# A change to a kernel

A Trainium2 kernel in raw Bass. Each change is traced through the code before it is run; then its result is given, and at the end why.

## The inputs

From the reference program:

~~~python
kernel_name = 'mk_perceiver_d4_seqx_r8_5e0c7f'
~~~

The reference program's inputs, by name, type and shape:

~~~text
x: float32 [128, 32, 128]
ctx_2048: float32 [128, 257, 256]
mask_BxS2_if0: int32 [128, 257]
L0_xattn_W_in: float32 [128, 128]
L0_xattn_b_in: float32 [128]
L0_xattn_g_res: float32 [128]
L0_xattn_g_init: float32 [256]
L0_attn_Wq: float32 [128, 128]
L0_attn_Wk: float32 [128, 32]
L0_attn_Wv: float32 [128, 32]
L0_attn_Wo: float32 [128, 128]
L0_ffn_w_q: float32 [128, 2048]
L0_ffn_bn_gamma: float32 [2048]
L0_ffn_bn_beta: float32 [2048]
L0_ffn_keys: float32 [8, 32, 2, 128]
L0_ffn_down_embed: float32 [1024, 128]
L0_ffn_up_embed: float32 [1024, 128]
L1_xattn_w_qkv: float32 [384, 128]
L1_xattn_w_proj: float32 [128, 128]
L1_xattn_b_proj: float32 [128]
L1_attn_W_in: float32 [128, 512]
L1_attn_conv_w: float32 [256, 1, 4]
L1_attn_W_x: float32 [256, 32]
L1_attn_W_dt: float32 [16, 256]
L1_attn_b_dt: float32 [256]
L1_attn_W_Bp: float32 [16, 256]
L1_attn_D_param: float32 [256]
L1_attn_W_out: float32 [256, 128]
L1_ffn_W_fc: float32 [512, 128]
L1_ffn_ln_w: float32 [512]
L1_ffn_ln_b: float32 [512]
L1_ffn_W_proj: float32 [128, 512]
L2_xattn_Wq: float32 [128, 1024]
L2_xattn_Wkv: float32 [256, 2048]
L2_xattn_null_kv: float32 [2, 64]
L2_xattn_Wout: float32 [1024, 128]
L2_xattn_ln_scale: float32 [128]
L2_xattn_ln_bias: float32 [128]
L2_attn_Wq: float32 [128, 128]
L2_attn_bq: float32 [128]
L2_attn_Wk: float32 [128, 128]
L2_attn_bk: float32 [128]
L2_attn_Wv: float32 [128, 128]
L2_attn_bv: float32 [128]
L2_attn_temperature: float32 [16, 1, 1]
L2_ffn_w1: float32 [512, 128]
L2_ffn_b1: float32 [512]
L2_ffn_w2: float32 [128, 512]
L2_ffn_b2: float32 [128]
L3_xattn_W_in: float32 [128, 128]
L3_xattn_b_in: float32 [128]
L3_xattn_g_res: float32 [128]
L3_xattn_g_init: float32 [256]
L3_attn_Wf: float32 [128, 1, 1]
L3_attn_Wi: float32 [128, 1, 1]
L3_attn_Wh: float32 [128, 1, 1]
L3_ffn_W_lin: float32 [128, 128]
L3_ffn_b_lin: float32 [128]
L3_ffn_gate_w: float32 [8, 128]
L3_ffn_left: float32 [8, 128, 4]
L3_ffn_right: float32 [8, 4, 128]
~~~

## The kernel

This version passes the check below. Parts that the changes do not touch are left out, as marked.

~~~python
from contextlib import ExitStack
import concourse.bass as bass
import numpy as np
from concourse import mybir
F32 = mybir.dt.float32
BF16 = mybir.dt.bfloat16
I32 = mybir.dt.int32
U32 = mybir.dt.uint32
ALU = mybir.AluOpType
ACT = mybir.ActivationFunctionType
X = mybir.AxisListType.X
XY = mybir.AxisListType.XY
ds = bass.ds
B, SEQ, D = 128, 32, 128
CTX, CD = 257, 256
P = 128
BT = P // SEQ
TILES = B * SEQ // P
HEADS = 16
G = 4
LN_EPS = 1e-5
CONST_WIDTHS = dict(ident=P, group=G, head4=G, head=HEADS, mod4=G, quad=G, sel=SEQ, band=SEQ, rope=4 * SEQ, decay=P, iota8=8)
# ... lines 23 to 26 left out
def constants():
    p = np.arange(P)
    c = {}
    c["ident"] = np.eye(P)
# ... lines 31 to 46 left out
    lag = np.where((k >= j) & (k // SEQ == j // SEQ), k - j, 0)
    c["decay"] = np.where((k >= j) & (k // SEQ == j // SEQ), np.exp(np.float64(logp)) * np.exp(-np.float64(dt) * lag), 0.0)
    c["iota8"] = np.broadcast_to(np.arange(8), (P, 8))
    return np.concatenate([c[n].astype(np.float32) for n in CONST_WIDTHS], axis=1)
class Core:
    def __init__(self, nc, dram, ctx):
        self.nc, self.dram, self.sems = nc, dram, []
# ... lines 54 to 57 left out
        self.ones = ctx.enter_context(nc.sbuf_tensor("ones", [P, P], F32))
        self.eps = ctx.enter_context(nc.sbuf_tensor("eps", [P, 1], F32))
        self.half = ctx.enter_context(nc.sbuf_tensor("minus_half", [P, 1], F32))
        self.psum = ctx.enter_context(nc.psum_tensor("psum", [P, 8, 512], F32))
    def c(self, name):
        return self.const[:, CONST_AT[name]:CONST_AT[name] + CONST_WIDTHS[name]]
    def sem(self, name):
        handle = self.nc.alloc_semaphore(name=name)
        self.sems.append(handle)
        return handle
# ... lines 68 to 71 left out
class Front:
    def __init__(self, core, stage, name, S, bank, transposed=True, rms=False, pack=1):
        nc = core.nc
        self.core, self.nc, self.S, self.bank, self.rms, self.pack = core, nc, S, bank, rms, pack
        sb = lambda n, w: stage.enter_context(nc.sbuf_tensor(f"{name}_front_{n}_sb", [P, S, w], F32))
        self.stats, self.mv, self.var, self.rstd = sb("stats", 6), sb("mv", 2), sb("var", 2), sb("rstd", 1)
        self.xn = sb("xn", D)
        if transposed:
            self.xnT = sb("xnT", P)
# ... lines 81 to 87 stand in the diff
            self.nc.vector.bn_stats(self.stats[:, s, :], self.core.x[:, ds(n + s, 1), :])
        dve.drain()
        for s in self.streams(only):
            self.nc.vector.bn_aggr(self.mv[:, s, :], self.stats[:, s, :]).then_inc(self.moments, 1)
    def pool_rstd(self, pool, n, only=None):
        streams = self.streams(only)
        lo, hi, count = streams[0], streams[-1] + 1, len(streams)
        var = self.mv[:, lo:hi, 1:2]
        column = lambda k: self.var[:, lo:hi, k:k + 1]
        spread_s = lambda t: t[:, :].rearrange("p (s a) -> p s a", a=1).to_broadcast([P, count, 1])
        eps, half = spread_s(self.core.eps), spread_s(self.core.half)
        pool.wait_ge(self.moments, n + hi)
        self.nc.gpsimd.tensor_tensor(column(0), var, eps, ALU.add)
        if self.rms:
            pool.drain()
            self.nc.gpsimd.tensor_tensor(column(1), column(0), eps, ALU.mult)
# ... lines 104 to 107 left out
    def dve_normalise(self, dve, n, only=None):
        for s in self.streams(only):
            dve.wait_ge(self.rstd_done, n + s + 1)
            self.nc.vector.tensor_scalar(self.xn[:, s, :], self.core.x[:, ds(n + s, 1), :], self.mv[:, s, 0:1],
                                         self.rstd[:, s, :], ALU.subtract, ALU.mult).then_inc(self.normed, 1)
    def pe_transpose(self, pe, n, only=None):
        for s in self.streams(only):
            pe.wait_ge(self.normed, n + s + 1)
            self.nc.tensor.transpose(self.bank(s)[:, 0:P], self.xn[:, s, :],
                                     self.core.c("ident")).then_inc(self.turned, 1)
    def act_copy(self, act, n, only=None):
        for s in self.streams(only)[::self.pack]:
            act.wait_ge(self.turned, n + s + self.pack)
            src = self.core.psum[:, s // self.pack, 0:self.pack * P] if self.pack > 1 else self.bank(s)[:, 0:P]
            self.nc.scalar.copy(self.xnT[:, s:s + self.pack, :],
                                src.rearrange("p (s w) -> p s w", w=P)).then_inc(self.xnT_done, self.pack)
def load(eng, items, sem):
    for dst, src in items:
        eng.dma_start(dst, src).then_inc(sem, 16)
    return 16 * len(items)
def add_to_x(core, t, update):
    return core.nc.vector.tensor_tensor(core.x[:, ds(t, 1), :], core.x[:, ds(t, 1), :], update, ALU.add)
def over_steps(eng, steps, step):
    with eng.Fori(0, steps - 1) as it:
        step(it, True)
    step(steps - 1, False)
def pipelined(eng, width, first, behind, step):
    valid = lambda t: lambda lag: 0 <= t - lag < TILES
    for t in range(first, width):
        step(t, t % width, valid(t))
    with eng.Fori(1, TILES // width - 1) as it:
        for j in range(width):
            step(it * width + j, j, lambda lag: True)
    for t in range(TILES - width, TILES + behind):
        step(t, t % width, valid(t))
def start(core):
    nc, dram = core.nc, core.dram
    LOADS = 4
    with ExitStack() as st:
        sb = lambda n, shape, dt=F32: st.enter_context(nc.sbuf_tensor(f"start_{n}", shape, dt))
# ... lines 148 to 162 left out
        const_in, x_in, lens_in, plug_out, plug_in = (
            core.sem(n) for n in ("const_in", "x_in", "lens_in", "plug_out", "plug_in"))
        plug_done, pos_done, pick_done, scanned, mat_done = (
            core.sem(n) for n in ("plug_done", "pos_done", "pick_done", "scanned", "mat_done"))
        ctx_in = [core.sem(f"ctx_in{q}") for q in range(LOADS)]
        squared, summed_part, summed, rs_done = (core.sem(n) for n in (
            "ctx_squared", "ctx_summed_part", "ctx_summed", "ctx_rs"))
        scratch = nc.dram_tensor("plug_scratch", (B, SEQ), F32).ap()
        block = st.enter_context(nc.Block())
        @block.sync
        def _(sp):
# ... lines 174 to 180 left out
            sp.dma_start(plug_all[:, :], flat.to_broadcast([P, B * SEQ])).then_inc(plug_in, 16)
        @block.gpsimd
        def _(pool):
            pool.wait_ge(const_in, 16)
            nc.gpsimd.memset(core.ones[:, :], 1.0)
            nc.gpsimd.memset(core.half[:, :], -0.5)
            nc.gpsimd.memset(core.eps[:, :], LN_EPS)
# ... lines 188 to 194 left out
        def _(act):
            part = TILES // LOADS
            for q in range(LOADS):
                for b in range(BT):
                    first = q * part * BT + b
# ... lines 200 to 209 left out
        def _(dve):
# ... lines 211 to 221 left out
            then_wait(nc.vector.tensor_reduce(bound[:, :], hit[:, :, :], X, ALU.max))
# ... lines 223 to 231 left out
            then_wait(nc.vector.tensor_scalar(plug_all[:, :], plug_all[:, :], rowpos[:, :], None, ALU.is_equal))
# ... lines 233 to 252 left out
        def _(pe):
            pe.wait_ge(pick_done, 1)
            pe.wait_ge(const_in, 16)
            for q in range(TILES * P // 512):
                nc.tensor.matmul(core.psum[:, q, :], core.c("decay"),
                                 pick[:, :, :, :].rearrange("p t b s -> p (t b s)")[:, q * 512:q * 512 + 512],
                                 start=True, stop=True).then_inc(scanned, 1)
def depool_cross(core, name):
    nc, dram = core.nc, core.dram
    S, PACK = 8, 4
    with ExitStack() as st:
        sb = lambda n, shape, dt=F32: st.enter_context(nc.sbuf_tensor(f"{name}_{n}", shape, dt))
# ... lines 265 to 271 left out
        front = Front(core, st, name, S, lambda s: core.psum[:, s // PACK, s % PACK * P:s % PACK * P + P], rms=True,
                      pack=PACK)
        out = lambda u: core.psum[:, 2 + u, :].rearrange("p (s d) -> p s d", d=D)
        w_in, w_done, copied, patch_done, x_b_done, out_done, added = (core.sem(f"{name}_{n}") for n in (
            "w_in", "w_done", "copied", "patch_done", "x_b_done", "out_done", "added"))
        block = st.enter_context(nc.Block())
        U = S // PACK
        @block.sync
        def _(sp):
            load(sp, [(w[:, :], dram[f"{name}_W_in_T"]), (g_res[:, :], dram[f"{name}_g_res"]),
                      (b_in[:, :], dram[f"{name}_b_in"].to_broadcast([P, D])),
                      (g_init[:, :], dram[f"{name}_g_init"][:, 0:D].to_broadcast([P, D]))], w_in)
        @block.gpsimd
        def _(pool):
# ... lines 286 to 288 left out
            def step(it, more):
# ... lines 290 to 293 left out
                for u in range(U):
                    pool.wait_ge(added, it * U + u + 1)
# ... lines 296 to 302 left out
        def _(act):
            with act.Fori(0, TILES // S) as it:
                for u in range(U):
                    act.wait_ge(out_done, it * U + u + 1)
                    nc.scalar.copy(mat[:, 4 * u:4 * u + 4, :], core.depool[:, ds(it * S + 4 * u, PACK), :]).then_inc(copied, 1)
                front.act_copy(act, it * S)
        @block.vector
        def _(dve):
            dve.wait_ge(w_in, 64)
            nc.vector.tensor_scalar(w[:, :], w[:, :], g_res[:, :], None, ALU.mult).then_inc(w_done, 1)
            def step(it, more):
                if more:
                    front.dve_moments(dve, (it + 1) * S)
                    dve.wait_ge(front.turned, (it + 1) * S)
# ... lines 317 to 346 left out
def rotary_attention(core, name):
    nc, dram = core.nc, core.dram
    W = 4
    with ExitStack() as st:
        sb = lambda n, shape, dt=F32: st.enter_context(nc.sbuf_tensor(f"{name}_{n}", shape, dt))
# ... lines 352 to 361 left out
        total = sb("total", [P, W, HEADS])
        probT = sb("probT", [P, W, BT, P])
        mixT = sb("mixT", [G * 8, W, G, P])
        bank_a = lambda s: core.psum[:, 2 * s, :]
        bank_b = lambda s: core.psum[:, 2 * s + 1, :]
        front = Front(core, st, name, W, bank_a)
# ... lines 368 to 371 left out
        block = st.enter_context(nc.Block())
        @block.sync
        def _(sp):
            load(sp, [(w_qk[:, :, :], dram[f"{name}_Wqk"]), (w_o[:, :, :], dram[f"{name}_Wo"])], w_in)
            sp.wait_ge(zeroed, 1)
            load(sp, [(w_v[:, g, 8 * g:8 * g + 8], dram[f"{name}_Wv"][:, 8 * g:8 * g + 8]) for g in range(G)], w_in)
        @block.gpsimd
        def _(pool):
# ... lines 380 to 385 left out
            def normalise(t, s):
                pool.wait_ge(summed, t + 1)
                nc.gpsimd.tensor_tensor(prob[:, s, :, :], prob[:, s, :, :], per_row(total[:, s, :]),
                                        ALU.mult).then_inc(normal, 1)
            def step(t, j, live):
                if live(3):
                    normalise(t - 3, (j - 3) % W)
                if live(-1):
                    front.pool_rstd(pool, t + 1 - (j + 1) % W, only=(j + 1) % W)
                if live(1):
                    mask(t - 1, (j - 1) % W)
# ... lines 397 to 399 left out
        def _(act):
            def turn_copy(t, s):
                act.wait_ge(turned, t + 1)
                nc.scalar.copy(probT[:, s, :, :], bank_a(s).rearrange("p (b w) -> p b w", b=BT)).then_inc(probT_done, 1)
            def exp(t, s):
                act.wait_ge(shifted, t + 1)
                nc.scalar.activation(prob[:, s, :, :], prob[:, s, :, :], ACT.Exp).then_inc(exped, 1)
# ... lines 407 to 426 left out
        def _(dve):
# ... lines 428 to 433 left out
            def turn_pairs(t, s):
                dve.wait_ge(projected, t + 1)
                pairs, waves = bank_b(s).rearrange("p (a f w) -> p a f w", a=2, f=2), rope.rearrange("p (a f) w -> p a f w", a=2)
                for part in range(2):
                    one = pairs[:, :, part, :].rearrange("p a (b w) -> p a b w", b=BT)
                    made = prod[:, s, :, :].rearrange("p a (b w) -> p a b w", b=BT) if part else one
# ... lines 440 to 474 left out
        def _(pe):
# ... lines 476 to 490 left out
            def turn(t, s):
                pe.wait_ge(normal, t + 1)
                for b in range(BT):
                    last = nc.tensor.transpose(bank_a(s)[:, b * P:(b + 1) * P],
                                               prob[:, s, b * G:(b + 1) * G, :].rearrange("p g k -> p (g k)"), core.c("ident"))
                last.then_inc(turned, 1)
# ... lines 497 to 503 left out
            def out(t, s):
                pe.wait_ge(mixT_done, t + 1)
                for h in range(G):
                    last = nc.tensor.matmul(bank_a(s)[:, 0:D], mixT[:, s, h, :], w_o[:, h, :], start=(h == 0), stop=(h == G - 1))
                last.then_inc(out_done, 1)
# ... lines 509 to 524 left out
def product_key_experts(core, name):
    nc, dram = core.nc, core.dram
    H, K, TOP, KG = 8, 32, 8, 16
    E = K * K
    with ExitStack() as outer:
        keep = lambda n, shape, dt=F32: outer.enter_context(nc.sbuf_tensor(f"{name}_{n}", shape, dt))
# ... lines 531 to 536 left out
        S, RING = 2, 4
        sb = keep
# ... lines 539 to 541 left out
        best = sb("best", [P, S, H, TOP])
        shift = sb("shift", [P, H, TOP])
        total = sb("total", [P, S, H])
# ... lines 545 to 548 left out
        weight = sb("weight", [P, E])
# ... lines 550 to 558 left out
        front = Front(core, outer, f"{name}2", S, lambda s: core.psum[:, 7, 0:P])
# ... lines 560 to 563 left out
        block = outer.enter_context(nc.Block())
# ... lines 565 to 635 left out
        def _(dve):
# ... lines 637 to 665 left out
            def weigh(t, s):
                dve.wait_ge(used, (t + 1) * H + RING)
                nc.vector.scalar_tensor_tensor(weight[:, :], value[:, s, :], 0.5, pair(2 * s), ALU.mult,
                                               ALU.mult).then_inc(mixed, 1)
# ... lines 670 to 760 left out
def query_keys(core, name, w_sim, b_sim, down, up, experts_in):
    nc, dram = core.nc, core.dram
    S, KG, K = 4, 16, 32
    TOKENS = B * SEQ
    with ExitStack() as st:
        sb = lambda n, shape, dt=F32: st.enter_context(nc.sbuf_tensor(f"{name}_keys_{n}", shape, dt))
# ... lines 767 to 781 left out
        front = Front(core, st, f"{name}1", S, None, transposed=False)
# ... lines 783 to 787 left out
        block = st.enter_context(nc.Block())
        @block.sync
        def _(sp):
            load(sp, [(w_q[:, :], dram[f"{name}_w_q"]), (w_qT[:, :, :], dram[f"{name}_w_q_T"]),
                      (keys[:, :, :], dram[f"{name}_keys"]), (gamma[:, :], dram[f"{name}_gamma"]),
                      (beta[:, :], dram[f"{name}_beta"])], wq_in)
            load(sp, [(down[:, :], dram[f"{name}_down_T"]), (up[:, :, :], dram[f"{name}_up"])], experts_in)
        @block.gpsimd
        def _(pool):
            nc.gpsimd.memset(zeros[:, :], 0.0).then_inc(zeroed, 1)
            nc.gpsimd.memset(halves[:, :], -0.5)
            with pool.Fori(0, TILES // S) as it:
                front.pool_rstd(pool, it * S)
            pool.wait_ge(var_done, 1)
            nc.gpsimd.tensor_tensor(rstd[:, :], var[:, :], halves[:, :], ALU.pow).then_inc(rstd_q, 1)
# ... lines 803 to 848 left out
            nc.tensor.transpose(core.psum[0:1, 0, 0:D], mean[:, :], core.c("ident")).then_inc(row_made, 1)
# ... lines 850 to 871 left out
def context_attention(core, name):
    nc, dram = core.nc, core.dram
    KEYS = CTX + SEQ
    scale = 8 ** -0.5
    with ExitStack() as outer:
        keep = lambda n, shape, dt=F32: outer.enter_context(nc.sbuf_tensor(f"{name}_{n}", shape, dt))
# ... lines 878 to 883 left out
        w_in, v_sent = core.sem(f"{name}_w_in"), core.sem(f"{name}_v_sent")
# ... lines 885 to 892 left out
        total = keep("total", [P, 2, G])
# ... lines 894 to 912 left out
        block = outer.enter_context(nc.Block())
# ... lines 914 to 920 left out
        def behind(t, b, before):
# ... lines 922 to 955 left out
        def _(pool):
# ... lines 957 to 970 left out
            def copy_end(t, b):
                ones = core.ones[:, 0:KEYS - 2 * P].rearrange("p (g w) -> p g w", g=1).to_broadcast([P, G, KEYS - 2 * P])
# ... lines 973 to 987 left out
        def _(act):
            def exps(t, b):
                for g in range(G):
                    act.wait_ge(maxed, (t * BT + b) * G + g + 1)
                    ins = nc.scalar.activation(prob[:, b % 2, g, :], scores(g), ACT.Exp, bias=nmax[:, b % 2, g:g + 1],
                                               accum_out=total[:, b % 2, g:g + 1])
# ... lines 994 to 1043 left out
        def _(pe):
            def score(t, b):
                pe.wait_ge(k_in[b], (t + 1) * 16)
                pe.wait_ge(prepared, t * BT + b + 1)
                for g in range(G):
                    rows = slice(32 * g, 32 * g + 32)
# ... lines 1050 to 1052 left out
            def turn(t, b):
# ... lines 1054 to 1111 left out
def own_qkv(core, name, qT, kT, v, v_rows, v_sent, scale, w_in, w_proj, b_proj):
    nc, dram = core.nc, core.dram
    S, U = 8, 2
    with ExitStack() as st:
        w = st.enter_context(nc.sbuf_tensor(f"{name}_w", [D, 3 * D], F32))
        front = Front(core, st, name, S, lambda s: core.psum[:, s // 4, s % 4 * P:s % 4 * P + P], pack=4)
        made, q_done, kv_done = (core.sem(f"{name}_own_{n}") for n in ("made", "q_done", "kv_done"))
        block = st.enter_context(nc.Block())
        @block.sync
        def _(sp):
            load(sp, [(w[:, :], dram[f"{name}_w_qkv_T"]), (w_proj[:, :], dram[f"{name}_w_proj_T"]),
                      (b_proj[:, :], dram[f"{name}_b_proj"])], w_in)
            for k in range(TILES // 4):
                sp.wait_ge(kv_done, k + 1)
                sp.dma_start(v_rows.rearrange("(t b) n w -> (b n) t w", b=BT)[:, 4 * k:4 * k + 4, :],
                             v[:, 4 * k:4 * k + 4, :]).then_inc(v_sent, 16)
        @block.gpsimd
        def _(pool):
            with pool.Fori(0, TILES // S) as it:
                front.pool_rstd(pool, it * S)
        tiles = lambda t: t.rearrange("p (t w) -> p t w", w=P)
        @block.scalar
        def _(act):
            with act.Fori(0, TILES // S) as it:
                front.act_copy(act, it * S)
                for u in range(U):
                    act.wait_ge(made, it * U + u + 1)
                    nc.scalar.activation(qT[:, ds(it * S + 4 * u, 4), :], tiles(core.psum[:, 2 + u, :]), ACT.Copy,
                                         scale=scale).then_inc(q_done, 1)
        @block.vector
        def _(dve):
            with dve.Fori(0, TILES // S) as it:
                front.dve_moments(dve, it * S)
                front.dve_normalise(dve, it * S)
                for u in range(U):
                    dve.wait_ge(made, it * U + u + 1)
                    nc.vector.tensor_copy(kT[:, ds(it * S + 4 * u, 4), :], tiles(core.psum[:, 4 + u, :]))
                    nc.vector.tensor_copy(v[:, ds(it * S + 4 * u, 4), :], tiles(core.psum[:, 6 + u, :])).then_inc(kv_done, 1)
        @block.tensor
        def _(pe):
            pe.wait_ge(w_in, 48)
            pe.sem_inc(q_done, U)
            with pe.Fori(0, TILES // S) as it:
                front.pe_transpose(pe, it * S)
                for u in range(U):
                    xnT = front.xnT[:, 4 * u:4 * u + 4, :].rearrange("p s w -> p (s w)")
# ... lines 1158 to 1165 left out
def gated_scan(core, name):
    nc, dram = core.nc, core.dram
    W, C, N, R = 4, 2, 512, 16
    STEPS = TILES // W
    TAPS = 4
    TOP = 1.0
    with ExitStack() as st:
        sb = lambda n, shape, dt=F32: st.enter_context(nc.sbuf_tensor(f"{name}_{n}", shape, dt))
        w_in = sb("w_in", [D, 2 * C, P])
# ... lines 1175 to 1188 left out
        xnT = sb("xnT", [D, 2, N])
        x_bank, low_bank = core.psum[:, 0, :], core.psum[:, 1, :]
        u_bank, z_bank, dt_bank = (lambda c, k=k: core.psum[:, k + c, :] for k in (2, 4, 6))
        front = Front(core, st, name, W, lambda s: x_bank[:, s * P:(s + 1) * P], transposed=False)
# ... lines 1193 to 1196 left out
        block = st.enter_context(nc.Block())
# ... lines 1198 to 1222 left out
        def _(act):
            def turn_copy(t):
                act.wait_ge(front.turned, (t + 1) * W)
                nc.scalar.copy(xnT[:, t % 2, :], x_bank).then_inc(front.xnT_done, 1)
# ... lines 1227 to 1242 left out
            def gates(t):
# ... lines 1244 to 1288 left out
            def add(t):
                dve.wait_ge(out_done, t + 1)
                x = core.x[:, t * W:(t + 1) * W, :]
                nc.vector.tensor_tensor(x, x, x_bank.rearrange("p (t w) -> p t w", w=D), ALU.add).then_inc(added, 1)
# ... lines 1293 to 1307 left out
        def _(pe):
# ... lines 1309 to 1314 left out
            def turn(t):
                if t >= 1:
                    pe.wait_ge(front.xnT_done, t)
                if t >= 5:
                    pe.wait_ge(added, t - 4)
                front.pe_transpose(pe, t * W)
# ... lines 1321 to 1330 left out
            def gate(t):
                for c in range(C):
                    nc.tensor.matmul(z_bank(c), w_in[:, C + c, :], xnT[:, t % 2, :], start=True, stop=True).then_inc(z_made, 1)
            def widen(t):
# ... lines 1335 to 1340 left out
                for c in range(C):
                    rows = slice(32 * c, 32 * c + 32)
                    nc.tensor.matmul(dt_bank(c), w_low[rows, :], low[rows, t % 2, :], start=True, stop=True).then_inc(dt_made, 1)
                for c in range(C):
                    rows = slice(64 + 32 * c, 96 + 32 * c)
# ... lines 1346 to 1374 left out
def ternary_ffn(core, name):
    nc, dram = core.nc, core.dram
    S, H = 4, 512
    C = H // P
    with ExitStack() as st:
        sb = lambda n, shape, dt=F32: st.enter_context(nc.sbuf_tensor(f"{name}_{n}", shape, dt))
# ... lines 1381 to 1392 left out
        bank_a = lambda s: core.psum[:, 2 * s, :]
        bank_b = lambda s: core.psum[:, 2 * s + 1, :]
        front = Front(core, st, name, S, bank_a)
# ... lines 1396 to 1399 left out
        block = st.enter_context(nc.Block())
        @block.sync
        def _(sp):
            load(sp, [(w_fc[:, :], dram[f"{name}_W_fc_T"]), (w_proj[:, :, :], dram[f"{name}_W_proj_T"]),
                      (ln_w[:, :], dram[f"{name}_ln_w"]), (ln_b[:, :], dram[f"{name}_ln_b"])], w_in)
# ... lines 1405 to 1506 left out
def wide_context_attention(core, name):
    with ExitStack() as outer:
        keep = lambda n, shape, dt=F32: outer.enter_context(core.nc.sbuf_tensor(f"{name}_{n}", shape, dt))
# ... lines 1510 to 1513 left out
        xnT = keep("xnT", [D, TILES, P])
# ... lines 1515 to 1519 left out
def fold_weights(core, name, m_h, u_h, w_null, v_null, last_rows):
    nc, dram = core.nc, core.dram
    F = 64
    with ExitStack() as st:
        sb = lambda n, shape, dt=F32: st.enter_context(nc.sbuf_tensor(f"{name}_{n}", shape, dt))
# ... lines 1525 to 1528 left out
        rows = sb("rows", [B, HEADS, D])
# ... lines 1530 to 1532 left out
        block = st.enter_context(nc.Block())
# ... lines 1534 to 1555 left out
        def _(dve):
# ... lines 1557 to 1559 left out
            for s in range(2):
                for g in range(2):
                    first = (8 * s + 4 * g) * HEADS + 8 * g + 4 * s
# ... lines 1563 to 1605 left out
    S, U = 8, 2
    with ExitStack() as st:
        front = Front(core, st, name, S, lambda s: core.psum[:, s // 4, s % 4 * P:s % 4 * P + P], transposed=False, pack=4)
        null_made = core.sem(f"{name}_null_tok_made")
        NULL = core.psum[:, 2, :]
        block = st.enter_context(nc.Block())
        @block.gpsimd
        def _(pool):
            with pool.Fori(0, TILES // S) as it:
                front.pool_rstd(pool, it * S)
        @block.scalar
        def _(act):
            with act.Fori(0, TILES // S) as it:
                for u in range(U):
                    act.wait_ge(front.turned, it * S + 4 * u + 4)
                    nc.scalar.copy(xnT[:, ds(it * S + 4 * u, 4), :],
                                   core.psum[:, u, :].rearrange("p (s w) -> p s w", w=P)).then_inc(front.xnT_done, 4)
            act.wait_ge(null_made, 1)
            nc.scalar.copy(null_tok[:, :, :, :], NULL.rearrange("p (t j c) -> p t j c", t=TILES, j=G))
        @block.vector
        def _(dve):
            with dve.Fori(0, TILES // S) as it:
                front.dve_moments(dve, it * S)
                dve.wait_ge(front.xnT_done, it * S + S)
                front.dve_normalise(dve, it * S)
# ... lines 1631 to 1640 left out
def wide_attention(core, name, st, m_h, u_h, v_null, last_rows, xnT, null_tok):
    nc, dram = core.nc, core.dram
    KEYS = CTX + 1
# ... lines 1644 to 1646 left out
    sb = lambda n, shape, dt=F32: st.enter_context(nc.sbuf_tensor(f"{name}_{n}", shape, dt))
# ... lines 1648 to 1654 left out
    total = sb("total", [P, 2, 2])
# ... lines 1656 to 1670 left out
     lastT_done, mixed, mix_out, tail_in, out_done, z_copied, z_done, z_used) = (core.sem(f"{name}_{n}") for n in (
         "ln_in", "zeroed", "q_made", "q_out", "null_first", "null_rest", "scored", "maxed", "exped",
         "scaled", "turned", "probT_done", "lastT_done", "mixed", "mix_out", "tail_in", "out_done", "z_copied",
         "z_done", "z_used"))
    block = st.enter_context(nc.Block())
# ... lines 1676 to 1884 left out
                nc.tensor.transpose(TURNED_TAIL, tail[:, s, :], core.c("ident")).then_inc(turned, 1)
# ... lines 1886 to 1913 left out
def folded_attention(core, name):
    nc, dram = core.nc, core.dram
    W, S = 4, 4
    CH = S * BT
    STEPS = TILES // S
    with ExitStack() as st:
        sb = lambda n, shape, dt=F32: st.enter_context(nc.sbuf_tensor(f"{name}_{n}", shape, dt))
# ... lines 1921 to 1929 left out
        rows = sb("rows", [P, 2, 3, CH, SEQ])
# ... lines 1931 to 1936 left out
        total = sb("total", [P, W, HEADS])
# ... lines 1938 to 1940 left out
        bank_a = lambda s: core.psum[:, 2 * s, :]
        bank_b = lambda s: core.psum[:, 2 * s + 1, :]
        front = Front(core, st, name, W, bank_a)
# ... lines 1944 to 1947 left out
        rows_in, stored, res_stored = ([core.sem(f"{name}_{n}{i}") for i in range(2)] for n in ("rows_in", "stored", "res_stored"))
        block = st.enter_context(nc.Block())
# ... lines 1950 to 2018 left out
            def step(t, j, live):
                if live(1):
                    share_out(t - 1, (j - 1) % W)
                if live(-2):
                    mask(t + 2, (j + 2) % (2 * S), lambda lag: live(lag - 2))
# ... lines 2024 to 2028 left out
        def _(act):
            def turn_copy(t, j, live):
                front.act_copy(act, t - j, only=j)
# ... lines 2032 to 2039 left out
            def exp(t, s):
                act.wait_ge(shifted, t + 1)
                nc.scalar.activation(prob[:, s, :, :], bank_b(s).rearrange("p (a w) -> p a w", w=SEQ),
                                     ACT.Exp).then_inc(exped, 1)
# ... lines 2044 to 2047 left out
            def step(t, j, live):
                if live(-1):
                    spread_q(t + 1, (j + 1) % (2 * S), lambda lag: live(lag - 1))
                if live(3):
                    keep(t - 3, (j - 3) % W)
                if live(0):
                    exp(t, j % W)
# ... lines 2055 to 2098 left out
        def _(pe):
# ... lines 2100 to 2118 left out
            def turn(t, s, live):
# ... lines 2120 to 2134 left out
            def step(t, j, live):
                if live(0):
                    score(t, j, live)
                    turn(t, j, live)
                if live(3):
                    mix(t - 3, (j - 3) % W)
# ... lines 2141 to 2144 left out
def quantised_ffn(core, name):
    nc, dram = core.nc, core.dram
    S, H = 4, 512
    C = H // P
    ROUND = 1.5 * 2.0 ** 23
    with ExitStack() as st:
        sb = lambda n, shape, dt=F32: st.enter_context(nc.sbuf_tensor(f"{name}_{n}", shape, dt))
# ... lines 2152 to 2161 left out
        xn = sb("xn_all", [P, TILES, D])
# ... lines 2163 to 2171 left out
        bank_a = lambda s: core.psum[:, 2 * s, :]
        bank_b = lambda s: core.psum[:, 2 * s + 1, :]
        front = Front(core, st, name, S, bank_a, transposed=False)
# ... lines 2175 to 2178 left out
        block = st.enter_context(nc.Block())
        @block.sync
        def _(sp):
            load(sp, [(w1[:, :], dram[f"{name}_w1_T"]), (w2[:, :, :], dram[f"{name}_w2_T"]),
                      (b12[:, 0:H], dram[f"{name}_b1"].to_broadcast([3, H])),
                      (b12[:, H:H + D], dram[f"{name}_b2"].to_broadcast([3, D]))], w_in)
# ... lines 2185 to 2195 left out
        def _(act):
            with act.Fori(0, TILES // S) as it:
                n = it * S
                for s in range(S):
                    act.wait_ge(turned, n + s + 1)
                    nc.scalar.copy(qT[:, s, 0, :], bank_a(s)[:, 0:P]).then_inc(qT_done, 1)
# ... lines 2202 to 2205 left out
            with act.Fori(0, TILES // S) as it:
                n = it * S
                for s in range(S):
                    act.wait_ge(turned2, n + s + 1)
                    nc.scalar.copy(qT[:, s, :, :], bank_a(s).rearrange("p (c w) -> p c w", c=C)).then_inc(hT_done, 1)
        @block.vector
        def _(dve):
# ... lines 2213 to 2247 left out
                nc.vector.tensor_scalar(b_parts[:, i, :], b_parts[:, i, :], core.c("ident")[0:3, i:i + 1], None, ALU.mult)
# ... lines 2249 to 2254 left out
            def round_x(n):
# ... lines 2256 to 2259 left out
                for s in range(S):
                    nc.vector.tensor_scalar(q[:, s, 0:D], xn[:, ds(n + s, 1), :], ROUND, None,
                                            ALU.subtract).then_inc(x_rounded, 1)
            def first_layer(it, more):
                n = it * S
                if more:
                    dve.drain()
                    dve.wait_ge(turned, n + S)
# ... lines 2268 to 2276 left out
            nc.vector.tensor_reduce(peaks[:, 3:4], peak_h[:, :], X, ALU.max).then_inc(peaks_h, 1)
# ... lines 2278 to 2280 left out
            def round_h(n):
# ... lines 2282 to 2285 left out
                for s in range(S):
                    nc.vector.tensor_scalar(q[:, s, :], h[:, ds(n + s, 1), :], ROUND, None,
                                            ALU.subtract).then_inc(h_rounded, 1)
            def second_layer(it, more):
# ... lines 2290 to 2294 left out
                for s in range(S):
                    dve.wait_ge(out_done, n + s + 1)
                    nc.vector.scalar_tensor_tensor(core.x[:, ds(n + s, 1), :], bank_b(s)[:, 0:D], scale[:, 1:2],
                                                   core.x[:, ds(n + s, 1), :], ALU.mult, ALU.add).then_inc(added, 1)
# ... lines 2299 to 2302 left out
        def _(pe):
            pe.wait_ge(w_in, 64)
            pe.sem_inc(gelued, S)
            pe.sem_inc(added, S)
            with pe.Fori(0, TILES // S) as it:
                n = it * S
                for s in range(S):
                    pe.wait_ge(x_rounded, n + s + 1)
                    nc.tensor.transpose(bank_a(s)[:, 0:P], q[:, s, 0:D], core.c("ident")).then_inc(turned, 1)
                for s in range(S):
# ... lines 2313 to 2315 left out
                    nc.tensor.matmul(bank_b(s), ones_b[:, :], bq[:, 0:H], start=False, stop=True).then_inc(wide, 1)
            with pe.Fori(0, TILES // S) as it:
# ... lines 2318 to 2324 left out
                for s in range(S):
                    pe.wait_ge(added, n + s + 1)
                    pe.wait_ge(hT_done, n + s + 1)
                    for c in range(C):
                        nc.tensor.matmul(bank_b(s)[:, 0:D], qT[:, s, c, :], w2q[:, c, :], start=(c == 0), stop=False)
                    nc.tensor.matmul(bank_b(s)[:, 0:D], ones_b[:, :], bq[:, H:H + D], start=False,
                                     stop=True).then_inc(out_done, 1)
def min_gru(core, name):
    nc, dram = core.nc, core.dram
    S, U = 8, 2
    N = S // U * P
    with ExitStack() as st:
        sb = lambda n, shape, dt=F32: st.enter_context(nc.sbuf_tensor(f"{name}_{n}", shape, dt))
# ... lines 2338 to 2348 left out
        front = Front(core, st, name, S, bank, pack=4)
        unit = lambda u: front.xnT[:, u * 4:u * 4 + 4, :].rearrange("p s w -> p (s w)")
        (w_in, signed, softs, diffs, gates, states, out_done) = (core.sem(f"{name}_{n}") for n in (
            "w_in", "signed", "softs", "diffs", "gates", "states", "out_done"))
        block = st.enter_context(nc.Block())
        @block.sync
        def _(sp):
            load(sp, [(w[:, :], dram[f"{name}_W"])], w_in)
        @block.gpsimd
        def _(pool):
            with pool.Fori(0, TILES // S) as it:
                front.pool_rstd(pool, it * S)
        @block.scalar
        def _(act):
            act.wait_ge(w_in, 16)
            with act.Fori(0, TILES // S) as it:
                front.act_copy(act, it * S)
# ... lines 2366 to 2371 left out
                for u in range(U):
                    nc.scalar.activation(soft[:, u, :, :], soft[:, u, :, :], ACT.Exp, scale=-1.0)
# ... lines 2374 to 2376 left out
                for u in range(U):
# ... lines 2378 to 2380 left out
                    nc.scalar.activation(i_gate[:, u, :], diff[:, u, :], ACT.Sigmoid).then_inc(gates, 1)
        @block.vector
        def _(dve):
            dve.wait_ge(w_in, 16)
            nc.vector.tensor_scalar(neg[:, :], w[:, :], -1.0, None, ALU.mult)
            def step(it, more):
                n = it * U
                for u in range(U):
                    dve.wait_ge(front.xnT_done, it * S + 4 * u + 4)
# ... lines 2390 to 2392 left out
                if more:
                    front.dve_moments(dve, (it + 1) * S)
                    front.dve_normalise(dve, (it + 1) * S)
# ... lines 2396 to 2400 left out
                for u in range(U):
                    nc.vector.tensor_tensor(diff[:, u, :], soft[:, u, 0, :], soft[:, u, 1, :],
                                            ALU.subtract).then_inc(diffs, 1)
                for u in range(U):
                    dve.wait_ge(gates, n + u + 1)
# ... lines 2406 to 2418 left out
            front.dve_moments(dve, 0)
            front.dve_normalise(dve, 0)
            over_steps(dve, TILES // S, step)
        @block.tensor
        def _(pe):
            with pe.Fori(0, TILES // S) as it:
                front.pe_transpose(pe, it * S)
                for u in range(U):
                    pe.wait_ge(states, it * U + u + 1)
                    for t in range(4):
                        last = nc.tensor.transpose(core.psum[:, 4 + u, t * P:(t + 1) * P],
                                                   state[:, u, t * P:(t + 1) * P], core.c("ident"))
                    last.then_inc(out_done, 1)
# ... lines 2432 to 2484 stand in the diff
                dve.drain()
# ... lines 2486 to 2554 stand in the diff
        start(core)
        for stage in (
            lambda: depool_cross(core, "L0_xattn"),
            lambda: rotary_attention(core, "L0_attn"),
            lambda: product_key_experts(core, "L0_ffn"),
            core.clear_sems,
            lambda: context_attention(core, "L1_xattn"),
            lambda: gated_scan(core, "L1_attn"),
            lambda: ternary_ffn(core, "L1_ffn"),
            core.clear_sems,
            lambda: wide_context_attention(core, "L2_xattn"),
            lambda: folded_attention(core, "L2_attn"),
            lambda: quantised_ffn(core, "L2_ffn"),
            core.clear_sems,
            lambda: depool_cross(core, "L3_xattn"),
            lambda: min_gru(core, "L3_attn"),
# ... lines 2571 to 2577 stand in the diff
    for n in ("L0_xattn", "L3_xattn"):
        a[f"{n}_W_in_T"] = v[f"{n}_W_in"].T
        a[f"{n}_g_res"] = v[f"{n}_g_res"].reshape(D, 1)
        a[f"{n}_b_in"] = v[f"{n}_b_in"].reshape(1, D)
        a[f"{n}_g_init"] = v[f"{n}_g_init"].reshape(1, CD)
    pair = np.arange(D) ^ 1
    wk = np.repeat(v["L0_attn_Wk"].reshape(D, G, 1, 8), G, axis=2).reshape(D, D)
    wq = v["L0_attn_Wq"]
    a["L0_attn_Wqk"] = np.stack([wq, wq[:, pair], wk, wk[:, pair]], axis=1)
# ... lines 2587 to 2642 left out
    dram = {k: nc.dram_tensor(f"{k}_dram", a.shape, mybir.dt.from_np(a.dtype), kind="ExternalInput").ap()
            for k, a in arrays.items()}
# ... lines 2645 to 2648 left out
~~~

## The check

Each version is built for the chip and then run in the instruction-level simulator with its race detector on. The run must end, and the outputs must be finite and agree with the reference within bounds. A version can fail by a data race, a semaphore race, a deadlock, NaN or inf, wrong values, a read of memory that it has not written, or a refusal by the build. The simulator fills memory that was never written with NaN and refuses most reads of bytes that still belong to an earlier tile.

## Change 1, to the kernel above

~~~diff
--- before.py
+++ after.py
@@ -81,7 +81,9 @@
         self.moments, self.rstd_done, self.normed, self.turned, self.xnT_done = (
             core.sem(f"{name}_front_{n}") for n in ("moments", "rstd_done", "normed", "turned", "xnT_done"))
     def streams(self, only):
-        return range(self.S) if only is None else range(only, only + 1)
+        if only is None:
+            return range(self.S)
+        return only if isinstance(only, range) else range(only, only + 1)
     def dve_moments(self, dve, n, only=None):
         dve.drain()
         for s in self.streams(only):
@@ -2432,53 +2434,95 @@
 def lora_experts(core, name):
     nc, dram = core.nc, core.dram
     S, E, R = 4, 8, 4
+    ER = E * R
+    GROUPS = TILES // S
     with ExitStack() as st:
         sb = lambda n, shape, dt=F32: st.enter_context(nc.sbuf_tensor(f"{name}_{n}", shape, dt))
         w = sb("w", [D, D])
-        w_gate = sb("w_gate", [D, E + E * R])
-        right = sb("right", [E * R, D])
-        b_lin = sb("b_lin", [1, D])
+        w_gate = sb("w_gate", [D, E + ER])
+        right = sb("right", [P, S, D])
+        b_lin = sb("b_lin", [P, D])
+        warm = sb("warm", [P, 1])
         gate = sb("gate", [P, S, E])
         best = sb("best", [P, S, E])
         index = sb("index", [P, S, E], U32)
         index_f = sb("index_f", [P, S, E])
         chosen = sb("chosen", [P, S, 2, E])
         total = sb("total", [P, S, 1])
-        narrow = sb("narrow", [P, S, E, R])
-        narrowT = sb("narrowT", [E * R, S, P])
-        bank_a = lambda s: core.psum[:, 2 * s, :]
-        bank_b = lambda s: core.psum[:, 2 * s + 1, :]
-        front = Front(core, st, name, S, bank_a)
-        (w_in, gated, shifted, exped, weighted, turned, narrowT_done, out_done) = (core.sem(f"{name}_{n}") for n in (
-            "w_in", "gated", "shifted", "exped", "weighted", "turned", "narrowT_done", "out_done"))
+        narrow = sb("narrow", [P, 2, S, ER])
+        narrowT = sb("narrowT", [S * ER, 2, P])
+        turn_bank = lambda v: core.psum[:, 3 * v, :]
+        gates = lambda v: core.psum[:, 3 * v + 1, 0:S * (E + ER)].rearrange("p (s w) -> p s w", s=S)
+        narrow_bank = lambda v: core.psum[:, 3 * v + 1, 256:256 + P]
+        made = lambda v: core.psum[:, 3 * v + 2, :].rearrange("p (s w) -> p s w", s=S)
+        front = Front(core, st, name, 2 * S, lambda s: turn_bank(s // S)[:, s % S * P:(s % S + 1) * P], transposed=False)
+        xnT = sb("xnT", [D, 3, S, P])
+        (zeroed, w_in, biased, xnT_done, gated, shifted, exped, weighted, turned, narrowT_done, out_done, added, stored) = (core.sem(f"{name}_{n}") for n in (
+            "zeroed", "w_in", "biased", "xnT_done", "gated", "shifted", "exped", "weighted", "turned", "narrowT_done", "out_done", "added", "stored"))
         block = st.enter_context(nc.Block())
+        slots = lambda v: range(v * S, (v + 1) * S)
+        def groups(first, behind, step):
+            for g in range(first, GROUPS + behind):
+                step(g, g % 2, lambda lag: 0 <= g - lag < GROUPS)
         @block.sync
         def _(sp):
             load(sp, [(w[:, :], dram[f"{name}_W_lin_T"]), (w_gate[:, :], dram[f"{name}_gate_left"]),
-                      (right[:, :], dram[f"{name}_right"]), (b_lin[:, :], dram[f"{name}_b_lin"])], w_in)
+                      (b_lin[:, :], dram[f"{name}_b_lin"].to_broadcast([P, D]))], w_in)
+            sp.wait_ge(zeroed, 1)
+            load(sp, [(right[s * ER:(s + 1) * ER, s, :], dram[f"{name}_right"]) for s in range(S)], w_in)
+            rows = dram["out"].rearrange("(t p) d -> p t d", p=P)
+            for g in range(GROUPS):
+                sp.wait_ge(added, g + 1)
+                sp.dma_start(rows[:, g * S:(g + 1) * S, :], core.x[:, g * S:(g + 1) * S, :]).then_inc(stored, 16)
+            sp.wait_ge(stored, 16 * GROUPS)
         @block.gpsimd
         def _(pool):
-            with pool.Fori(0, TILES // S) as it:
-                front.pool_rstd(pool, it * S)
+            def step(g, v, live):
+                if live(-2):
+                    front.pool_rstd(pool, g * S + 2 * S - v * S, only=slots(v))
+                if live(0):
+                    x = core.x[:, g * S:(g + 1) * S, :]
+                    pool.wait_ge(front.normed, (g + 1) * S)
+                    nc.gpsimd.tensor_tensor(x, x, b_lin[:, :].rearrange("p (s d) -> p s d", s=1).to_broadcast([P, S, D]),
+                                            ALU.add).then_inc(biased, 1)
+            nc.gpsimd.memset(right[:, :, :], 0.0).then_inc(zeroed, 1)
+            front.pool_rstd(pool, 0, only=slots(0))
+            front.pool_rstd(pool, 0, only=slots(1))
+            pool.wait_ge(w_in, 16 * (3 + S))
+            groups(0, 0, step)
         @block.scalar
         def _(act):
-            with act.Fori(0, TILES // S) as it:
-                n = it * S
-                front.act_copy(act, n)
-                for s in range(S):
-                    act.wait_ge(shifted, n + s + 1)
-                    nc.scalar.activation(gate[:, s, :], gate[:, s, :], ACT.Exp,
-                                         accum_out=total[:, s, :]).then_inc(exped, 1)
-                for s in range(S):
-                    act.wait_ge(turned, n + s + 1)
-                    nc.scalar.copy(narrowT[:, s, :], bank_a(s)[0:E * R, 0:P]).then_inc(narrowT_done, 1)
+            def narrow_copy(g, v):
+                act.wait_ge(turned, g + 1)
+                nc.scalar.copy(narrowT[:, v, :], narrow_bank(v)).then_inc(narrowT_done, 1)
+            def turn_copy(g, v):
+                act.wait_ge(front.turned, (g + 1) * S)
+                if g >= 3:
+                    act.wait_ge(out_done, g - 2)
+                nc.scalar.copy(xnT[:, g % 3, :, :], turn_bank(v).rearrange("p (s w) -> p s w", s=S)).then_inc(xnT_done, 1)
+            def exp(g):
+                act.wait_ge(shifted, g + 1)
+                nc.scalar.activation(gate[:, :, :], gate[:, :, :], ACT.Exp).then_inc(exped, 1)
+            def step(g, v, live):
+                if live(1):
+                    narrow_copy(g - 1, 1 - v)
+                if live(-1):
+                    turn_copy(g + 1, 1 - v)
+                if live(0):
+                    exp(g)
+            nc.scalar.activation(warm[:, :], core.eps[:, :], ACT.Exp)
+            groups(-1, 1, step)
         @block.vector
         def _(dve):
-            def step(it, more):
-                n = it * S
-                for s in range(S):
-                    dve.wait_ge(gated, n + s + 1)
-                    nc.vector.tensor_copy(gate[:, s, :], bank_a(s)[:, P:P + E])
+            def moments(g, v):
+                front.dve_moments(dve, g * S - v * S, only=slots(v))
+            def normalise(g, v, waits):
+                if waits:
+                    dve.wait_ge(front.turned, (g - 1) * S)
+                front.dve_normalise(dve, g * S - v * S, only=slots(v))
+            def choose(g, v):
+                dve.wait_ge(gated, g + 1)
+                nc.vector.tensor_copy(gate[:, :, :], gates(v)[:, :, 0:E])
                 dve.drain()
                 for s in range(S):
                     nc.vector.max(best[:, s, :], gate[:, s, :])
@@ -2486,69 +2530,85 @@
                 for s in range(S):
                     nc.vector.max_index(index[:, s, :], best[:, s, :], gate[:, s, :])
                 dve.drain()
+                nc.vector.tensor_tensor(gate[:, :, :], gate[:, :, :], best[:, :, 0:1].to_broadcast([P, S, E]),
+                                        ALU.subtract).then_inc(shifted, 1)
                 nc.vector.tensor_copy(index_f[:, :, :], index[:, :, :])
-                for s in range(S):
-                    nc.vector.tensor_scalar(gate[:, s, :], gate[:, s, :], best[:, s, 0:1], None,
-                                            ALU.subtract).then_inc(shifted, 1)
-                dve.drain()
-                for s in range(S):
-                    for k in range(2):
-                        nc.vector.tensor_scalar(chosen[:, s, k, :], core.c("iota8"), index_f[:, s, k:k + 1], None,
-                                                ALU.is_equal)
+                dve.drain()
+                nc.vector.tensor_tensor(chosen[:, :, :, :],
+                                        core.c("iota8").rearrange("p (a b e) -> p a b e", a=1, b=1).to_broadcast([P, S, 2, E]),
+                                        index_f[:, :, 0:2].rearrange("p s (k e) -> p s k e", e=1).to_broadcast([P, S, 2, E]),
+                                        ALU.is_equal)
                 dve.drain()
                 nc.vector.tensor_tensor(chosen[:, :, 0, :], chosen[:, :, 0, :], chosen[:, :, 1, :], ALU.add)
-                dve.drain()
-                for s in range(S):
-                    dve.wait_ge(exped, n + s + 1)
-                    nc.vector.reciprocal(total[:, s, :], total[:, s, :])
-                dve.drain()
-                for s in range(S):
-                    nc.vector.scalar_tensor_tensor(gate[:, s, :], gate[:, s, :], total[:, s, :], chosen[:, s, 0, :],
-                                                   ALU.mult, ALU.mult)
-                dve.drain()
-                for s in range(S):
-                    weight = gate[:, s, :].rearrange("p (e r) -> p e r", r=1).to_broadcast([P, E, R])
-                    nc.vector.tensor_tensor(narrow[:, s, :, :],
-                                            bank_a(s)[:, P + E:P + E + E * R].rearrange("p (e r) -> p e r", r=R),
-                                            weight, ALU.mult).then_inc(weighted, 1)
-                if more:
-                    front.dve_moments(dve, n + S)
-                    front.dve_normalise(dve, n + S)
-                for s in range(S):
-                    dve.wait_ge(out_done, n + s + 1)
-                    add_to_x(core, n + s, bank_b(s)[:, 0:D])
-            front.dve_moments(dve, 0)
-            front.dve_normalise(dve, 0)
-            over_steps(dve, TILES // S, step)
+            def weigh(g, v):
+                dve.wait_ge(exped, g + 1)
+                nc.vector.tensor_reduce(total[:, :, 0], gate[:, :, :], X, ALU.add)
+                nc.vector.tensor_tensor(chosen[:, :, 1, :], gate[:, :, :], chosen[:, :, 0, :], ALU.mult)
+                dve.drain()
+                nc.vector.reciprocal(total[:, :, :], total[:, :, :])
+                dve.drain()
+                nc.vector.tensor_tensor(chosen[:, :, 1, :], chosen[:, :, 1, :], total[:, :, :].to_broadcast([P, S, E]), ALU.mult)
+                dve.drain()
+                weight = chosen[:, :, 1, :].rearrange("p s (e r) -> p s e r", r=1).to_broadcast([P, S, E, R])
+                nc.vector.tensor_tensor(narrow[:, v, :, :].rearrange("p s (e r) -> p s e r", r=R),
+                                        gates(v)[:, :, E:E + ER].rearrange("p s (e r) -> p s e r", r=R), weight,
+                                        ALU.mult).then_inc(weighted, 1)
+            def add(g, v):
+                dve.wait_ge(out_done, g + 1)
+                dve.wait_ge(biased, g + 1)
+                x = core.x[:, g * S:(g + 1) * S, :]
+                nc.vector.tensor_tensor(x, x, made(v), ALU.add).then_inc(added, 1)
+            def step(g, v, live):
+                if live(0):
+                    choose(g, v)
+                if live(-2):
+                    moments(g + 2, v)
+                if live(0):
+                    weigh(g, v)
+                if live(-2):
+                    normalise(g + 2, v, True)
+                if live(1):
+                    add(g - 1, 1 - v)
+            moments(0, 0)
+            moments(1, 1)
+            normalise(0, 0, False)
+            normalise(1, 1, False)
+            groups(0, 1, step)
         @block.tensor
         def _(pe):
-            pe.wait_ge(w_in, 64)
-            with pe.Fori(0, TILES // S) as it:
-                n = it * S
-                front.pe_transpose(pe, n)
-                for s in range(S):
-                    pe.wait_ge(front.xnT_done, n + s + 1)
-                    nc.tensor.matmul(bank_a(s)[:, P:P + E + E * R], front.xnT[:, s, :], w_gate[:, :], start=True,
-                                     stop=True).then_inc(gated, 1)
-                for s in range(S):
-                    pe.wait_ge(weighted, n + s + 1)
-                    nc.tensor.transpose(bank_a(s)[0:E * R, 0:P],
-                                        narrow[:, s, :, :].rearrange("p e r -> p (e r)"),
-                                        core.c("ident")).then_inc(turned, 1)
-                for s in range(S):
-                    out = bank_b(s)[:, 0:D]
-                    nc.tensor.matmul(out, front.xnT[:, s, :], w[:, :], start=True, stop=False)
-                    nc.tensor.matmul(out, core.ones[0:1, :], b_lin[:, :], start=False, stop=False)
-                    pe.wait_ge(narrowT_done, n + s + 1)
-                    nc.tensor.matmul(out, narrowT[:, s, :], right[:, :], start=False, stop=True).then_inc(out_done, 1)
-def finish(core):
-    nc = core.nc
-    stored = core.sem("stored")
-    with nc.Block() as block:
-        @block.sync
-        def _(sp):
-            sp.dma_start(core.dram["out"].rearrange("(t p) d -> p t d", p=P), core.x[:, :, :]).then_inc(stored, 16)
-            sp.wait_ge(stored, 16)
+            def turn(g, v):
+                for s in slots(v):
+                    pe.wait_ge(front.normed, g * S - v * S + s + 1)
+                    nc.tensor.transpose(turn_bank(v)[:, s % S * P:(s % S + 1) * P], front.xn[:, s, :],
+                                        core.c("ident")).then_inc(front.turned, 1)
+            def gate_and_left(g, v):
+                pe.wait_ge(xnT_done, g + 1)
+                for s in range(S):
+                    last = nc.tensor.matmul(gates(v)[:, s, :], xnT[:, g % 3, s, :], w_gate[:, :], start=True, stop=True)
+                last.then_inc(gated, 1)
+            def turn_narrow(g, v):
+                pe.wait_ge(weighted, g + 1)
+                nc.tensor.transpose(narrow_bank(v), narrow[:, v, :, :].rearrange("p s r -> p (s r)"),
+                                    core.c("ident")).then_inc(turned, 1)
+            def out(g, v, waits):
+                if waits:
+                    pe.wait_ge(added, g - 1)
+                pe.wait_ge(narrowT_done, g + 1)
+                for s in range(S):
+                    nc.tensor.matmul(made(v)[:, s, :], xnT[:, g % 3, s, :], w[:, :], start=True, stop=False)
+                    last = nc.tensor.matmul(made(v)[:, s, :], narrowT[:, v, :], right[:, s, :], start=False, stop=True)
+                last.then_inc(out_done, 1)
+            def step(g, v, live):
+                if live(1):
+                    turn_narrow(g - 1, 1 - v)
+                if live(-1):
+                    turn(g + 1, 1 - v)
+                if live(1):
+                    out(g - 1, 1 - v, live(3))
+                if live(-1):
+                    gate_and_left(g + 1, 1 - v)
+            pe.wait_ge(w_in, 16 * (3 + S))
+            groups(-1, 1, step)
 def program(nc, dram):
     with ExitStack() as ctx:
         core = Core(nc, dram, ctx)
@@ -2571,7 +2631,6 @@
             lambda: lora_experts(core, "L3_ffn"),
         ):
             stage()
-        finish(core)
 def layouts(v):
     a = {"constants": constants(), "x": v["x"].reshape(B * SEQ, D), "ctx_2048": v["ctx_2048"],
          "mask_BxS2_if0": v["mask_BxS2_if0"]}
~~~

### Trace

1. The diff, hunk by hunk.
 - `streams` also accepts a `range`.
 - `lora_experts` gets new buffers: `right` [P,S,D], `b_lin` [P,D], `warm`, `narrow` and `narrowT` with two slots, `xnT` with three.
 - PSUM for v=0/1: `turn_bank` is bank 0/3, `gates` and `narrow_bank` share bank 1/4 (columns 0–159 and 256–383), `made` is bank 2/5.
 - `front` has 8 slots, and there are new semaphores.
 - SP loads `right` as four diagonal blocks and stores `out` per group.
 - Pool: memset of `right`, rstd two groups ahead, bias added to x.
 - ACT: `narrow_copy`, `turn_copy`, one `exp` per group.
 - DVE: `choose`, `moments`, `weigh`, `normalise`, `add`, with several drains moved or removed.
 - PE: `turn`, `gate_and_left`, `turn_narrow`, `out`.
 - `finish` is removed.

2. Loop sizes. TILES = 128·32/128 = 32, so GROUPS = 8. PE and ACT run g = -1..8, DVE 0..8, Pool 0..7. At g=-1, v = 1 and `live(-1)` gives `turn(0, 0)`. At g=8, `live(1)` gives group 7 with slot 1. Parities agree.

3. Setup. Is `right` read before it is written? Pool's memset increments `zeroed`, SP waits for it and then loads rows 32s..32s+31 of plane s. PE and Pool wait for 16·(3+4) = 112 on `w_in`, the exact sum of seven DMAs. The blocks that were not loaded hold zeros, so `narrowT` (128 rows of s·32+er) times `right[:, s, :]` selects tile s. `warm` reads `core.eps`, written in `start`. This closes.

4. Front counts. `pool_rstd(pool, g*S + 2*S - v*S, only=slots(v))` waits for `n + hi` = 4g+8-4v+4v+4 = 4(g+3), which is groups 0..g+2. `normalise(g+2)` waits for `front.turned` ≥ 4(g+1), so the transposes of group g, which read the same `xn` slots, are done. The increment of `rstd_done` is left out; the printed `count` covers the streams. mv and rstd are rewritten only after DVE's normalise of group g and the drain that opens `dve_moments`.

5. PSUM bank 1/4. Could PE's `gate_and_left(g+1)` overwrite or collide with ACT's read of the narrow transpose of g-1? In PE's step g, `out(g-1)` comes earlier and waits for `narrowT_done` ≥ g, so the copy has finished. DVE's last read of those gates raised `weighted` to g, awaited in `turn_narrow(g-1)`. For bank 0/3, `turn(g+1)` follows `gate_and_left(g-1)`, which waited for `xnT_done` ≥ g. For bank 2/5, `out(g-1)` waits for `added` ≥ g-2, covering group g-3. No collision here.

6. Accumulation in `made`. For each s a `start=True` matmul is followed at once by its `start=False` partner. The PSUM page of the Trainium skill says the start clears the bits of the whole bank, but the earlier s groups are complete by then and their data stays. Values hold.

7. SBUF rings. `xnT[:, g % 3]`: `turn_copy(g)` waits for `out_done` ≥ g-2, hence group g-3 is done. `narrow` slot v at `weigh(g)`: `gated` ≥ g+1 was raised by PE after `turn_narrow(g-2)`. `narrowT`: `turned` ≥ g is raised after `out(g-3)`, and the tensor engine page says matmuls complete in program order. All close.

8. x. Pool adds the bias to group g after `normed` ≥ 4(g+1), the last DVE read of the raw tiles. DVE's `add` waits for `biased` and `out_done`, SP for `added`. Each of the eight groups is stored and SP waits for 128. Nothing is lost with `finish`.

9. Deadlock. In step g, ACT's `exp(g)` needs `choose(g)` and follows `turn_copy(g+1)`, which needs PE's `turn(g+1)`, which needs `normalise(g+1)` from DVE's step g-1. PE's `gate_and_left(g+1)` itself waits only for that ACT copy, behind `turn_narrow(g-1)`, `turn(g+1)` and `out(g-1)` in PE's step g. DVE's `weigh(g)` needs `exp(g)`. No cycle appears.

10. DVE dependencies inside one group. `choose` drains between copy, max, max_index, subtract, the compare, and the sum. Its last instruction is `nc.vector.tensor_tensor(chosen[:, :, 0, :], chosen[:, :, 0, :], chosen[:, :, 1, :], ALU.add)`, with no drain and no increment behind it; the old `dve.drain()` there is removed. `weigh` issues a `tensor_reduce` of `gate` and then `nc.vector.tensor_tensor(chosen[:, :, 1, :], gate[:, :, :], chosen[:, :, 0, :], ALU.mult)`. What separates the write of `chosen[..0..]` from that read?

11. For g = 0..5, `if live(-2): moments(g + 2, v)` stands between, and `dve_moments` begins with `dve.drain()`; it drains again after `bn_stats`. The dependency is closed there.

12. For g = 6, `live(-2)` tests 0 <= 8 < 8, false; for g = 7, 9 < 8, false. `moments` is skipped. What remains is `dve.wait_ge(exped, g + 1)`. `exped` comes from ACT after `shifted`, and `shifted` was incremented by the subtract, before the index copy, the compare and the sum. The wait therefore says nothing about the sum's completion. The drain before the sum also lies too early, and the first drain in `weigh` comes after the multiply.

13. Does the engine's own queue order it? The Trainium skill's VectorE page warns that the pipeline flush does not make a same-engine read-after-write safe without a semaphore. It also measured that one intervening DVE op removed the stale read, and the reduce is such an op. That is a chip observation about values, not an ordering edge of the program. `weigh` itself puts a drain between its other dependent vector operations. The multiply also overwrites `chosen[..1..]`, which the sum reads. With no drain or semaphore, the pair is unordered for the detector.

14. Other DVE pairs at the tail: `choose(7)` rewriting `gate` and `chosen` follows drains in `weigh(6)` and its own drains. `add` touches x and `made` only. Nothing more is found.

15. Weighing. Banks, rings, counts and arithmetic hold. The one open pair is the sum and the multiply on `chosen` in groups 6 and 7, where the drain borrowed from `moments` disappears. It occurs on every schedule, and values would likely still be right, so the forecast is a data race reported on the vector engine.

Verdict before the run: it fails with a data race (chance of passing: 10 in 100).

### Result

The version failed with a data race.

~~~text
RaceCondition: Single-core race (core 0)
READ(L3_ffn_chosen) without proper synchronization with prior op WRITE(L3_ffn_chosen) which is DVE instruction #7410, but this READ is only synchronized with DVE instructions through #7409.
Prior Instruction I-14145 : DVE TensorTensor out=[dt.float32@L3_ffn_chosen_set:[[64, 128], [16, 4], [1, 8]]] in=[dt.float32@L3_ffn_chosen_set:[[64, 128], [16, 4], [1, 8]], dt.float32@L3_ffn_chosen_set+8:[[64, 128], [16, 4], [1, 8]]] op=AluOpType.add 
Current Instruction I-14148 : DVE TensorTensor out=[dt.float32@L3_ffn_chosen_set+8:[[64, 128], [16, 4], [1, 8]]] in=[dt.float32@L3_ffn_gate_set:[[32, 128], [1, 32]], dt.float32@L3_ffn_chosen_set:[[64, 128], [16, 4], [1, 8]]] op=AluOpType.mult 
~~~

## Trying a fix

Steps 10 to 12 found this. Prior write #7410 (I-14145) is the add on `chosen[:, :, 0, :]`; current read I-14148 is the mult in `weigh`, synchronised only through #7409. A drain must separate them for every g; `weigh` can supply it without relying on `moments`.

~~~diff
--- before.py
+++ after.py
@@ -2542,4 +2542,5 @@
                 nc.vector.tensor_tensor(chosen[:, :, 0, :], chosen[:, :, 0, :], chosen[:, :, 1, :], ALU.add)
             def weigh(g, v):
+                dve.drain()
                 dve.wait_ge(exped, g + 1)
                 nc.vector.tensor_reduce(total[:, :, 0], gate[:, :, :], X, ALU.add)
~~~

The drain now follows the sum in program order and precedes the multiply in all eight groups, so both the read of plane 0 and the overwrite of plane 1 are ordered. It changes no semaphore count and takes no space, and it waits only for earlier vector work, so it adds no cycle. The remaining risk is a second race, hidden so far, in the rings or in left-out lines; the trace found none. Chance of passing: 88 in 100.

The patched version passed the check.

The pass confirms that a drain at the head of `weigh` closes the fault (not run on a chip). "A drain must separate them for every g" is too strong: a semaphore raised by the sum and awaited before the multiply would also do, and groups 0 to 5 already had the drains of `moments`. There the new drain orders slightly more: `weigh` now also waits for `bn_aggr`. The end of `choose`, before `moments`, is another place.

## Why change 1 failed

The rule, from the checker's message and the VectorE page: program order alone does not make a vector read of an earlier vector write safe; a wait helps only if its increment follows the write. Before the change, a drain stood behind the sum, ahead of the instruction that read its result.

On a chip the outcome is unclear: that page measured one intervening DVE op removing the stale read, and `tensor_reduce` stands between, but that is no guarantee (not run).

The trace in hindsight. The forecast of the trace was right. Steps 10 to 12 hold and decide it.

Recounted: 16·(3+4) = 112; 4g+8-4v+4v+4 = 4(g+3); 8 stores of 16 give 128.

Step 13's doubt, whether the intervening reduce counts as ordering, is settled for the checker: it does not. The overwrite of `chosen[:, :, 1, :]` that the step adds is not named by the message; the same added drain orders it too. Step 4 leaned on a left-out `rstd_done` increment. The pass of the patched version supports steps 3 to 9 in the simulator only.

To carry over. When a drain between two dependent vector instructions is dropped because a helper called between them drains, trace the trips of the pipeline where that helper is skipped, here the last ones, and check whether the increment that the remaining wait counts is ordered before or after the write.
